# A change to a kernel

A Trainium2 kernel in raw Bass. Each change is traced through the code before it is run; then its result is given, and at the end why.

## The inputs

From the reference program:

~~~python
kernel_name = 'mk_adaln_ffn_d2_seqx_r8_23f270'
~~~

The reference program's inputs, by name, type and shape:

~~~text
x: float32 [2, 512, 128]
cond_1024: float32 [2, 128]
mask_Bx1x1xS_ff0: float32 [2, 1, 1, 512]
L0_cond_c_attn_w: float32 [128, 384]
L0_cond_c_attn_b: float32 [384]
L0_cond_c_proj_w: float32 [128, 128]
L0_cond_c_proj_b: float32 [128]
L0_cond_uk_w: float32 [128, 128]
L0_cond_uk_b: float32 [128]
L0_cond_uv_w: float32 [128, 128]
L0_cond_uv_b: float32 [128]
L0_ffn_expert_tokens: float32 [8, 128]
L0_ffn_W1: float32 [8, 128, 512]
L0_ffn_b1: float32 [8, 512]
L0_ffn_W2: float32 [8, 512, 512]
L0_ffn_b2: float32 [8, 512]
L0_ffn_W3: float32 [8, 512, 128]
L0_ffn_b3: float32 [8, 128]
L1_cond_weight: float32 [1, 128, 128, 1]
L1_ffn_gate_w: float32 [128, 8]
L1_ffn_c_fc: float32 [8, 128, 512]
L1_ffn_fc_bias: float32 [8, 1, 512]
L1_ffn_c_proj: float32 [8, 512, 128]
L1_ffn_proj_bias: float32 [8, 1, 128]
~~~

## The kernel

This version passes the check below. Parts that the changes do not touch are left out, as marked.

~~~python
from contextlib import ExitStack
import concourse.bass as bass
from concourse import mybir
ALU = mybir.AluOpType
ACT = mybir.ActivationFunctionType
F32 = mybir.dt.float32
BF16 = mybir.dt.bfloat16
F16 = mybir.dt.float16
I32 = mybir.dt.int32
U32 = mybir.dt.uint32
AX_X = mybir.AxisListType.X
P = 128
B, S, D = 2, 512, 128
R = S // P
H, HD = 16, 8
G = 4
NG = H // G
KC = S // P
# ... lines 19 to 62 left out
def score_units():
    out = []
    for kc in range(KC):
# ... lines 66 to 73 left out
def build(nc, x, cond, mask, attn_w, attn_b, proj_w, proj_b, uk_w, uk_b, uv_w, uv_b,
          et, W1, b1, W2, b2, W3, b3, l1w, gate_w, c_fc, fc_b, c_proj, pr_b, out):
    ctx = ExitStack()
    with ctx:
# ... lines 78 to 81 left out
        q_rows_d = [dram(f"q_rows{b}", (ROWS, H, S), BF16) for b in range(B)]
        k_rows_d = [dram(f"k_rows{b}", (ROWS, H, IMG + S), BF16) for b in range(B)]
# ... lines 84 to 90 left out
        with ExitStack() as pre:
            early = sb("early", [P, 4, H, 32], F32, pre)
            hsel, place, onec, vplace = (early[:, n] for n in range(4))
            k32 = sb("k32", [P, B, IMG + S], F32, pre)
            xT = sb("xT", [P, B, S], F32, pre)
            q32 = sb("q32", [P, B, S], F32, pre)
# ... lines 97 to 102 left out
            vb_bc = sb("vb_bc", [P, D], F32, pre)
# ... lines 104 to 114 left out
        ident = sb("ident", [P, P])
# ... lines 116 to 121 left out
        wc_sb = sb("wc_sb", [P, B, P])
        wcT_sb = sb("wcT_sb", [P, B, P])
# ... lines 124 to 157 left out
        with ExitStack() as at:
# ... lines 159 to 167 left out
            on_sb = sb("on_sb", [P, 2, H, HD], F32, at)
            mA = sb("mA", [P, B, KC, H], F32, at)
# ... lines 170 to 173 left out
            nrm = sb("nrm", [P, B, 8], F32, at)
            causal_a = sb("causal_a", [P, P], BF16, at)
            hmask = sb("hmask", [P, H], F32, at)
            head_of = sb("head_of", [P, H], F32, at)
            v_sb = sb("v_sb", [P, B, KC, H, HD + 1], F32, at)
            vimg = sb("vimg", [P, B], F32, at)
            kimg_bd = sb("kimg_bd", [P, B, H], F32, at)
            vimg_bd = sb("vimg_bd", [P, B, H, 32], F32, at)
            simg = sb("simg", [P, B, KC, H], F32, at)
            negm = sb("negm", [P, KC, G], F32, at)
            mr = sb("mr", [P, KC, G], F32, at)
            mp = sb("mp", [P, KC, 3, G], BF16, at)
            rden = sb("rden", [P, H], F32, at)
# ... lines 187 to 246 left out
        (x_in, rows_in, wqkv_in, uk_in, cond_in, mask_in, misc_in, b3_in, w_hi, w_lo, prb_in,
         zero_out, zero0_out) = sems(
            "x_in rows_in wqkv_in uk_in cond_in mask_in misc_in b3_in w_hi w_lo prb_in "
# ... lines 250 to 252 left out
        pool_step, dve_step, act_step, ident_ready, consts, zeroed = sems(
            "pool_step dve_step act_step ident_ready consts zeroed")
        (xT_done, xT_ready, cols_done, cols_ready, img_done, qkv_done, qkv_ready, hi_ready,
         mid_ready, parts_ready, v_done, v_ready, simg_done, simg_ready, vimg_done, vimg_ready,
         var_ready, sqrt_ready, wc_ready, wcT_done, wcT_ready, mask_ready, kbd_ready, vplace_ready) = sems(
            "xT_done xT_ready cols_done cols_ready img_done qkv_done qkv_ready hi_ready "
            "mid_ready parts_ready v_done v_ready simg_done simg_ready vimg_done vimg_ready "
            "var_ready sqrt_ready wc_ready wcT_done wcT_ready mask_ready kbd_ready vplace_ready")
# ... lines 261 to 291 left out
            def step(ins):
                nonlocal steps
                steps += 1
                ins.then_inc(stepped, 1)
                eng.wait_ge(stepped, steps)
            return step
        groups = B * NG
        def a_pieces(n):
            out = [("score", n, t, hp) for t in range(KC) for hp in range(G // 2)] if n < groups else []
# ... lines 301 to 305 left out
        def b_pieces():
            out = [[] for _ in range(groups + 1)]
            for c in range(groups * KC + 1):
                n, kc = divmod(c, KC)
                if c < groups * KC:
                    units = ([0] if kc == 0 else []) + chunk_units(kc)
                    out[n] += [("s", n, k) for k in units]
                if c:
                    out[n] += [("pv", *divmod(c - 1, KC))]
# ... lines 315 to 336 left out
        def bank(n):
            return pair[n // 2][:, n % 2, :] if n < 4 else single[n - 4][:, :]
# ... lines 339 to 348 left out
        def chunk_of(w):
            n, k = divmod(w, NU)
            return n * KC + UNITS[k][0]
# ... lines 352 to 374 left out
        def _(sp):
# ... lines 376 to 387 left out
            for to, source, signal in (
                    (vb_bc[:, :], attn_b[2 * D:3 * D].partition_broadcast(P), cond_in),
                    (mask_sb[:, :], mask.rearrange("b i j s -> (b i j) s"), mask_in),
                    (lw_sb, l1w.rearrange("a o i c -> (a o) (i c)"), cond_in),
                    (cond_bc[:, 0, :], cond[0].partition_broadcast(P), cond_in),
                    (cond_bc[:, 1, :], cond[1].partition_broadcast(P), cond_in),
# ... lines 394 to 488 left out
        def _(pool):
# ... lines 490 to 494 left out
            step(pool.memset(ident[:, :], 0.0))
            pool.affine_select(out=ident[:, :], in_=ident[:, :], compare_op=ALU.not_equal, fill=1.0, base=0,
# ... lines 497 to 510 left out
            step(pool.affine_select(out=hmask[:, :], in_=hmask[:, :], compare_op=ALU.is_ge, fill=0.0,
                                    base=0, pattern=[[-HD, H]], channel_multiplier=1))
            step(pool.affine_select(out=hmask[:, :], in_=hmask[:, :], compare_op=ALU.is_ge, fill=0.0,
                                    base=HD - 1, pattern=[[HD, H]], channel_multiplier=-1))
            pool.tensor_copy(hsel[:, :, 0], hmask[:, :])
            pool.affine_select(out=place[:, :, 0:HD], in_=place[:, :, 0:HD], compare_op=ALU.not_equal,
                               fill=1.0, base=0, pattern=[[-HD, H], [-1, HD]], channel_multiplier=1)
            at_one = onec[:, :, HD].rearrange("p (g j) -> p g j", j=G)
# ... lines 519 to 531 left out
            last.then_inc(consts, 1)
# ... lines 533 to 596 left out
            for i in range(NB):
# ... lines 598 to 605 left out
                if i == LEAD + E // 2 + 1:
# ... lines 607 to 609 left out
                    pool.iota(free_row[:, :], [[P, CHUNKS]], base=FREE1, channel_multiplier=1, **any_f
                              ).then_inc(consts, 1)
# ... lines 612 to 658 left out
        def _(act):
# ... lines 660 to 663 left out
            for t, col in ((qr, 1), (kr, 2)):
# ... lines 665 to 667 left out
                if col == 1:
                    act.wait_ge(wqkv_in, 16)
                    act.copy(wqk[:, :, :].rearrange("p i (d h) -> p i d h", h=H),
# ... lines 671 to 673 left out
                    act.copy(rows_own[own, :].rearrange("p (d h) -> p d h", h=H), by_dim(rows_sb[own, :])
# ... lines 675 to 682 left out
            for n in range(2 * B):
                b, i = divmod(n, 2)
                w = IMG + S if i else S
                src = k32[:, b, :] if i else q32[:, b, :]
                act.wait_ge(qkv_ready, n + 1)
                act.copy(part[:, n, 0, 0:w], src).then_inc(hi_ready, 1)
                act.wait_ge(mid_ready, n + 1)
                act.copy(part[:, n, 1, 0:w], res[:, i, 0:w]).then_inc(act_step, 1)
            act.wait_ge(var_ready, 1)
            act.activation(nrm[:, :, 2], nrm[:, :, 1], ACT.Sqrt).then_inc(sqrt_ready, 1)
# ... lines 693 to 696 left out
            act.activation(warm[:, 0:1], ident[:, 0:1], ACT.Exp)
            act.wait_ge(parts_ready, 2 * B)
            for piece in schedule:
# ... lines 700 to 707 left out
                if k == 0:
                    if n >= 2:
                        act.wait_ge(pv_done, (n - 2) * KC + 1)
# ... lines 711 to 719 left out
            act.wait_ge(pv_done, groups * KC)
# ... lines 721 to 748 left out
            act.activation(warm[:, 1:2], ident[:, 0:1], ACT.Gelu)
# ... lines 750 to 769 left out
            for b in range(B):
                act.wait_ge(xcT_done, b + 1)
                act.copy(xcT[:, b].rearrange("p r n -> p (r n)"), bank(XC_BANKS[b][1])).then_inc(xcT_ready, 1)
                act.wait_ge(xc_done, b + 1)
                act.copy(sent[:, b, 0, :, 0:D], bank(XC_BANKS[b][0]).rearrange("p (r d) -> p r d", d=D)
# ... lines 775 to 778 left out
            def copy_product(e):
# ... lines 780 to 782 left out
                act.copy(tgT[:, e % 2, 0, :], bank(0)[:, 0:CAP]).then_inc(tgT_hi, 1)
                act.wait_ge(early_done, 2 * e + 2)
                act.copy(tgT[:, e % 2, 1, :], bank(1)[:, 0:CAP]).then_inc(tgT_ready, 1)
# ... lines 786 to 810 left out
        def _(pe):
            mm, tr = pe.matmul, pe.transpose
            pe.wait_ge(ident_ready, 1)
            pe.wait_ge(x_in, 16)
            for b in range(B):
                for r in range(R):
                    ins = tr(bank(b)[:, r * P:(r + 1) * P], x_sb[:, b, r, :], ident[:, :])
                ins.then_inc(xT_done, 1)
            pe.wait_ge(rows_in, 16 * 9)
            pe.wait_ge(uk_in, 32)
            tr(bank(2)[:, 0:N_ROWS], rows_sb[0:N_ROWS, :], ident[0:N_ROWS, 0:N_ROWS])
            own = slice(ROW_QK, ROW_UK + 1)
            pe.wait_ge(own_ready, 1)
            tr(bank(2)[:, own], rows_own[own, :], ident[own, own])
            tr(bank(2)[:, P:2 * P], uk_sb, ident[:, :])
            tr(bank(2)[:, 2 * P:3 * P], uv_sb, ident[:, :]).then_inc(cols_done, 1)
            pe.wait_ge(xT_ready, 1)
            pe.wait_ge(wqk_ready, 1)
            mm(bank(4), wqk[:, 0, :], xT[:, 0, :], start=True, stop=True).then_inc(qkv_done, 1)
            mm(bank(5), wqk[:, 1, :], xT[:, 0, :], start=True, stop=True).then_inc(qkv_done, 1)
            pe.wait_ge(cols_ready, 1)
            mm(bank(3)[:, 0:B], ukT, cols[:, ROW_IMG:ROW_IMG + B], start=True, stop=True)
            mm(bank(3)[:, B:2 * B], uvT, cols[:, ROW_IMG:ROW_IMG + B], start=True, stop=True
               ).then_inc(img_done, 1)
            pe.wait_ge(xT_ready, 2)
            mm(bank(6), wqk[:, 0, :], xT[:, 1, :], start=True, stop=True).then_inc(qkv_done, 1)
            mm(bank(7), wqk[:, 1, :], xT[:, 1, :], start=True, stop=True).then_inc(qkv_done, 1)
            for b in range(B):
                for kc in range(KC):
# ... lines 840 to 870 stand in the diff
                if n < SLOTS:
                    pe.wait_ge(masked, 48)
                pe.wait_ge(qk_in[n % SLOTS], 32 if n < SLOTS else 32 + 96)
                n_keys = (t + 1) * P
                for i in range(2):
                    j = 2 * hp + i
                    to = a_bank(("score", n, t, hp))[:, i, :]
                    mm(to[:, 0:n_keys], qr[:, n % SLOTS, j, t * P:(t + 1) * P],
                       kr[:, n % SLOTS, j, IMG:IMG + n_keys], start=True, stop=False)
                    ins = mm(to[:, t * P:n_keys], identb[:, :], causal_a[:, :], start=False, stop=True)
                return ins
# ... lines 882 to 887 stand in the diff
                    pe.wait_ge(max_in[n % SLOTS], 48 * (n // SLOTS + 1))
                    for j in range(G):
                        ins = mm(to[32 * j:32 * (j + 1), :], kr[:, n % SLOTS, j, 0:IMG], qr[:, n % SLOTS, j, :],
                                 start=True, stop=True, tile_position=(0, 32 * j))
                    return ins
                kc, heads, j0 = UNITS[k - 1]
                width = S - kc * P
                for i in range(heads):
                    ins = mm(to[:, i * width:(i + 1) * width],
                             kr[:, n % SLOTS, j0 + i, IMG + kc * P:IMG + (kc + 1) * P],
                             qr[:, n % SLOTS, j0 + i, kc * P:], start=True, stop=True, skip_group_check=True)
                return ins
            def values(n, kc):
                b, g = divmod(n, NG)
                pe.wait_ge(cut_ready, p_index(n, chunk_units(kc)[-1]) + 1)
                if kc == 0:
                    pe.wait_ge(exp_done, s_index(n, 0) + 1)
                    if n:
                        pe.wait_ge(o_ready, n)
                    mm(bank(7), vimg_bd[:, b, g * G:(g + 1) * G, :].rearrange("p h c -> p (h c)"),
                       pimg[:, n % 2, :], start=True, stop=False, skip_group_check=True)
                width = S - kc * P
                for k in chunk_units(kc):
                    _, heads, j0 = UNITS[k - 1]
                    w = p_index(n, k)
                    for i in range(heads):
                        j = j0 + i
                        ins = mm(bank(7)[32 * j:32 * j + HD + 1, kc * P:], v_sb[:, b, kc, g * G + j, :],
                                 p_ring[:, w % P_RING, i * width:(i + 1) * width], start=False,
                                 stop=(kc == KC - 1), tile_position=(0, 32 * j), skip_group_check=True)
                return ins
            for piece in schedule:
                kind, *arg = piece
                if kind == "s":
                    second_scores(*arg).then_inc(s_done, 1)
                    continue
                if kind == "pv":
                    values(*arg).then_inc(pv_done, 1)
# ... lines 926 to 929 left out
                if kind == "score":
                    ins = score(*arg)
                elif kind == "maxT":
                    pe.wait_ge(m_parts, arg[0] + 1)
                    to = to.bitcast(BF16)
                    for t in range(KC):
                        ins = tr(to[0:3 * G, t * P:(t + 1) * P], mp[:, t, :, :].rearrange("p m h -> p (m h)"),
                                 identb[:, :])
                elif kind == "on":
                    b, r = arg
                    pe.wait_ge(o_ready, (b + 1) * NG)
                    for g in range(NG):
                        ins = tr(to[:, g * P:(g + 1) * P], o_sb[:, (b * NG + g) % O_RING, r::R], ident[:, :])
                elif kind == "onT":
                    b, r = arg
                    pe.wait_ge(a_used, a_at[("on", b, r)] + 1)
                    ins = tr(to[:, 0:P], on_sb[:, r % 2].rearrange("p h d -> p (h d)"), ident[:, :])
                elif kind == "aT":
                    b, = arg
                    pe.wait_ge(misc_in, 32)
                    pe.wait_ge(a_used, a_at[("onT", b, R - 1)] + 1)
                    ins = mm(to, proj_sb[:, :], onT[:, :, :].rearrange("p r q -> p (r q)"), start=True, stop=True)
                elif kind == "a":
                    b, = arg
                    pe.wait_ge(a_used, a_at[("aT", b)] + 1)
                    for r in range(R):
                        ins = tr(to[:, r * P:(r + 1) * P], aT[:, r, :], ident[:, :])
                elif kind == "route":
                    b, = arg
                    pe.wait_ge(a_used, a_at[("aT", b)] + 1)
                    for r in range(R):
                        ins = mm(to[:, r * E:(r + 1) * E], aT[:, r, :], cols[:, ROW_ET:ROW_ET + E],
                                 start=True, stop=True)
                elif kind == "count":
                    b, = arg
                    pe.wait_ge(cnt_ready, b + 1)
                    ins = mm(to[:, 0:E], tri[:, :], cntb[:, 0, b, :], start=True, stop=(b == 0))
                    for b_ in range(b):
                        ins = mm(to[:, 0:E], onesb[:, :], cntb[:, 0, b_, :], start=False, stop=(b_ == b - 1))
                else:
                    for b in range(B):
                        ins = mm(to[:, 0:E], onesb[:, :], cntb[:, 0, b, :], start=(b == 0), stop=(b == B - 1))
                ins.then_inc(a_done, 1)
            def gather_x(i):
                if i:
                    pe.wait_ge(xgT_ready, i)
                for part in range(2):
                    for q in range(B * R):
                        pe.wait_ge(marked, i * B * R + q + 1)
                        b, r = divmod(q, R)
                        ins = mm(bank(0)[:, part * P:(part + 1) * P],
# ... lines 981 to 983 left out
            def transpose_x(i):
# ... lines 985 to 988 left out
                for q in range(2):
                    ins = tr(to[:, q * P:(q + 1) * P], xg[:, s, q * D:(q + 1) * D], identh[:, :])
                ins.then_inc(tx_done, 1)
            def first_layer(i, e):
# ... lines 993 to 996 left out
                for m in range(HC):
                    for n, (wq, xq) in enumerate(PRODUCTS):
                        ins = mm(bank(1 + s)[:, m * P:(m + 1) * P], w1_all[wq][:, bass.ds(e * HID + m * P, P)],
                                 xgT[:, s, xq, :], start=(n == 0), stop=(n == len(PRODUCTS) - 1))
                ins.then_inc(mm1_done, 1)
            def second_layer(i, e):
# ... lines 1003 to 1006 left out
                for k in range(HC):
                    for n, (wq, hq) in enumerate(PRODUCTS):
                        ins = mm(bank(3), h1[:, s, hq, k * P:(k + 1) * P], w2_sb[k][wq][:, bass.ds(e * HID, HID)],
                                 start=(k == 0 and n == 0), stop=(k == HC - 1 and n == len(PRODUCTS) - 1))
                ins.then_inc(mm2_done, 1)
            def transpose_z(i):
# ... lines 1013 to 1015 left out
                for m in range(HC):
                    ins = tr(bank(4)[:, m * P:(m + 1) * P], z32[:, m * P:(m + 1) * P], ident[:, :])
                ins.then_inc(tz_done, 1)
            def third_layer(i, e):
# ... lines 1020 to 1023 left out
                for k in range(HC):
                    for n, (wq, hq) in enumerate(PRODUCTS):
                        ins = mm(bank(5)[:, 0:D], h2[:, s, hq, k * P:(k + 1) * P],
# ... lines 1027 to 1032 left out
            pe.wait_ge(w_lo, PAIRS)
            first_layer(0, 0)
            gather_x(2)
            first_layer(1, 1)
            of = list(range(LEAD))
            for i in range(NB):
                if i < LEAD and i % 2 == 0:
                    pe.wait_ge(w_lo, second_ready(i // 2))
                second_layer(i, of[i])
                if i + 3 < NB and i + 3 >= len(of):
                    if i + 3 == LEAD:
                        pe.wait_ge(tab_ready, 1)
                    of += table(mybir.EngineType.PE, 0, i + 3, 1)
                if i == 0:
                    first_layer(2, of[2])
                    transpose_z(0)
                    continue
                if i == 1:
                    pe.wait_ge(w_lo, LAST_PAIR)
                    third_layer(0, of[0])
                    transpose_x(GATHERED)
                    transpose_z(1)
                    first_layer(GATHERED, of[GATHERED])
                    transpose_x(GATHERED + 1)
                    continue
                if i + 2 < NB:
                    first_layer(i + 2, of[i + 2])
                if i + 3 < NB:
# ... lines 1061 to 1066 stand in the diff
                for b in range(B):
                    for r in range(R):
                        ins = mm(bank(6 + b)[:, r * D:(r + 1) * D], onehot_back[n][:, b, r, :],
                                 y_sb[:, (NSTORED + n) % 2, :], start=(n == 0 and r == 0),
                                 stop=(n == 1), skip_group_check=True)
                    ins.then_inc(back_spread, 1)
            spread_back(0)
            third_layer(NB - 1, of[NB - 1])
            spread_back(1)
            def logits(b):
                pe.wait_ge(xcT_ready, b + 1)
                for r in range(R):
# ... lines 1079 to 1084 stand in the diff
                    ins = mm(bank(XC_BANKS[b][1])[:, r * D:(r + 1) * D], x_sb[:, b, r, :], wcT_sb[:, b, :],
                             start=True, stop=True)
                ins.then_inc(xcT_done, 1)
                for r in range(R):
                    ins = mm(bank(XC_BANKS[b][0])[:, r * D:(r + 1) * D], wcT_sb[:, b, :], x_sb[:, b, r, :],
                             start=True, stop=True)
                ins.then_inc(xc_done, 1)
                logits(b)
            c1 = cntb[:, :, :, :].rearrange("p k b e -> p (k b) e")
            for n in range(2 * B):
                if n < 2:
                    pe.wait_ge(cnt1_ready, n + 1)
                to = bank(7)[:, n * E:(n + 1) * E]
                ins = mm(to, tri[:, :], c1[:, n, :], start=True, stop=(n == 0))
                for before in range(n):
                    ins = mm(to, onesb[:, :], c1[:, before, :], start=False, stop=(before == n - 1))
            ins.then_inc(rank1_done, 1)
            def gather(e):
                for part, (parts_made, bank_read) in enumerate(((xc_hi, tgT_hi), (xc_lo, tgT_ready))):
                    pe.wait_ge(parts_made, B)
                    if e:
                        pe.wait_ge(bank_read, e)
                    for q in range(B * R):
                        pe.wait_ge(onehot_ready, e * B * R + q + 1)
                        b, r = divmod(q, R)
                        ins = mm(bank(part)[:, 0:CAP], xc16[part][:, b, r * D:(r + 1) * D], onehot[e % 2][:, q, :],
                                 start=(q == 0), stop=(q == B * R - 1))
                    ins.then_inc(early_done, 1)
            def chunk_ids():
                pe.wait_ge(split_slots, 2)
                for n in range(2 * B * R):
                    ins = mm(bank(5)[:, 0:CHUNKS], within16[:, n, :], chunk16[:, n, :], start=(n == 0),
                             stop=(n == 2 * B * R - 1))
                ins.then_inc(id_done, 1)
            def transpose_t(e):
# ... lines 1120 to 1124 left out
                for c, at, end, to in own_chunks(e):
                    ins = tr(bank(e % 2)[:, to:to + end - at], tg[at:end, (e - EARLY) // 2, c, :],
                             ident[at:end, at:end])
                ins.then_inc(tt_done, 1)
            def hidden(e):
                pe.wait_ge(fc_lo, 2 * e + 2)
                pe.wait_ge(tgT_ready, e + 1)
                for c in range(HC):
# ... lines 1133 to 1135 left out
                    for i, (wq, xq) in enumerate(PRODUCTS):
                        ins = mm(bank(FC_BANKS[c])[:, 0:CAP], fc16[wq][e][:, c * P:(c + 1) * P],
                                 tgT[:, e % 2, xq, :], start=(i == 0), stop=(i == len(PRODUCTS) - 1))
                    ins.then_inc(fc_done, 1)
            def project(e):
# ... lines 1141 to 1143 left out
                for t, (_, at, end, to) in enumerate(own_chunks(e)):
                    for c in range(HC):
                        for i, (wq, hq) in enumerate(PRODUCTS):
                            ins = mm(bank(4 + e % 2)[at:end, t * D:(t + 1) * D],
# ... lines 1148 to 1167 left out
        def _(dve):
            step = stepper(dve, dve_step)
            tt, ts, copy = dve.tensor_tensor, dve.tensor_scalar, dve.tensor_copy
# ... lines 1171 to 1173 left out
            dve.tensor_reduce(head_of[:, :], ident[:, :].rearrange("p (d h) -> p h d", h=H), AX_X, ALU.add)
            for b in range(B):
                dve.wait_ge(xT_done, b + 1)
                copy(xT[:, b, :].rearrange("d (p r) -> d r p", r=R),
                     bank(b).rearrange("d (r p) -> d r p", r=R)).then_inc(xT_ready, 1)
            dve.wait_ge(cols_done, 1)
            copy(cols[:, :], bank(2)[:, 0:N_ROWS])
            copy(ukT.rearrange("p (d h) -> p d h", h=H), by_dim(bank(2)[:, P:2 * P]))
            copy(uvT, bank(2)[:, 2 * P:3 * P]).then_inc(cols_ready, 1)
            dve.wait_ge(cols_ready, 1)
            def qkv(n):
                b, i = divmod(n, 2)
                dve.wait_ge(qkv_done, n + 1)
                if i == 0:
                    ts(q32[:, b, :], bank(4 + n), cols[:, ROW_QK:ROW_QK + 1], SM_SCALE, ALU.add, ALU.mult
                       ).then_inc(qkv_ready, 1)
                else:
                    ts(k32[:, b, IMG:], bank(4 + n), cols[:, ROW_QK + 1:ROW_QK + 2], None, ALU.add
                       ).then_inc(qkv_ready, 1)
            def residue(n):
                b, i = divmod(n, 2)
                w = IMG + S if i else S
                src = k32[:, b, :] if i else q32[:, b, :]
                dve.wait_ge(hi_ready, n + 1)
                tt(res[:, i, 0:w], src, part[:, n, 0, 0:w], ALU.subtract).then_inc(mid_ready, 1)
            def last_part(n):
                b, i = divmod(n, 2)
                w = IMG + S if i else S
                dve.wait_ge(act_step, n + 1)
                tt(part[:, n, 2, 0:w], res[:, i, 0:w], part[:, n, 1, 0:w], ALU.subtract
                   ).then_inc(parts_ready, 1)
            qkv(0)
            dve.wait_ge(img_done, 1)
            dve.memset(k32[:, :, 0:IMG], 0.0)
            step(ts(vimg[:, :], bank(3)[:, B:2 * B], cols[:, ROW_UV:ROW_UV + 1], None, ALU.add))
            step(ts(k32[:, :, 0], bank(3)[:, 0:B], cols[:, ROW_UK:ROW_UK + 1], None, ALU.add))
            qkv(1)
            residue(0)
            dve.wait_ge(consts, 1)
            for b in range(B):
                ins = ts(kimg_bd[:, b, :], head_of[:, :], k32[:, b, 0:1], None, ALU.mult)
            ins.then_inc(kbd_ready, 1)
            last_part(0)
            residue(1)
            ts(vplace, place, vimg[:, 0:1], None, ALU.mult).then_inc(vplace_ready, 1)
# ... lines 1219 to 1263 stand in the diff
                    dve.wait_ge(zero0_out, 16 * N_ZERO0)
                dve.wait_ge(w_hi, n + 1)
                _, (hi, lo) = w_tile(n)
                dve.scalar_tensor_tensor(out=lo, in0=w_ring[n % W_RING][:, :], scalar=W_UP, in1=hi,
                                         op0=ALU.mult, op1=ALU.subtract).then_inc(w_lo, 1)
            def maxima(n, first, last):
                b, g = divmod(n, NG)
                mine = slice(g * G, (g + 1) * G)
                if first == 0:
                    dve.wait_ge(a_used, a_at[("score", n, KC - 1, G // 2 - 1)] + 1)
                    if n:
                        dve.wait_ge(a_done, a_at[("maxT", n - 1)] + 1)
                for at_step in range(first, last):
                    if at_step == 0:
                        step(tt(mr[:, :, :], mA[:, b, :, mine], simg[:, b, :, mine], ALU.max))
                    elif at_step == 1:
                        step(ts(negm[:, :, :], mr[:, :, :], -1.0, None, ALU.mult))
                    elif at_step == 2:
                        step(copy(mp[:, :, 0, :], negm[:, :, :]))
                    elif at_step == 3:
                        step(tt(mr[:, :, :], negm[:, :, :], mp[:, :, 0, :], ALU.subtract))
                    elif at_step == 4:
                        step(copy(mp[:, :, 1, :], mr[:, :, :]))
                    else:
                        tt(mp[:, :, 2, :], mr[:, :, :], mp[:, :, 1, :], ALU.subtract).then_inc(m_parts, 1)
            def choose(b):
                for r in range(R):
                    ins = dve.max(top_v[:, b, r, :], lg[:, b, r, :])
                step(ins)
                for r in range(R):
                    ins = dve.max_index(top_i[:, b, r, :], top_v[:, b, r, :], lg[:, b, r, :])
                step(ins)
                step(copy(top_f[:, b, :, 0:2], top_i[:, b, :, 0:2]))
                for k in range(2):
                    ins = tt(oh[:, k, b], iota_e[:, :, :], top_f[:, b, :, k:k + 1].broadcast_to([P, R, E]),
                             ALU.is_equal)
                step(ins)
            for piece in schedule:
                kind, *arg = piece
# ... lines 1303 to 1308 stand in the diff
                    if kc == KC - 1:
                        dve.wait_ge(pv_done, (n + 1) * KC)
                        if n >= O_RING:
                            dve.wait_ge(a_done, a_at[("on", (n - O_RING) // NG, R - 1)] + 1)
                        copy(o_sb[:, n % O_RING, :], bank(7)).then_inc(o_ready, 1)
                    continue
                if piece in (("aT", B - 1), ("route", B - 1)):
                    low_part(W3_FIRST + (kind == "route"))
                dve.wait_ge(a_done, a_at[piece] + 1)
                got = a_bank(piece)
                flat = got[:, 0, :]
                if kind == "score":
                    n, t, hp = arg
                    b, g = divmod(n, NG)
                    dve.tensor_reduce(mA[:, b, t, g * G + 2 * hp:g * G + 2 * hp + 2],
                                      got[:, :, 0:(t + 1) * P], AX_X, ALU.max).then_inc(a_used, 1)
                    if n and t == 0:
                        maxima(n - 1, 3 * hp, 3 * hp + 3)
                    if (n, t, hp) == (groups - 1, KC - 1, G // 2 - 1):
                        maxima(n, 0, 6)
                elif kind == "maxT":
                    n, = arg
                    if n >= 2:
                        dve.wait_ge(max_in[(n - 2) % SLOTS], 48 * ((n - 2) // SLOTS + 1))
                    copy(mrow[:, n % 2, :], flat.bitcast(BF16)[0:3 * G, 0:S]).then_inc(a_used, 1)
                elif kind == "on":
                    b, r = arg
                    view = flat.rearrange("p (h c) -> p h c", c=32)
                    dve.wait_ge(a_used, a_at[piece])
                    step(dve.reciprocal(rden[:, :], view[:, :, HD]))
                    tt(on_sb[:, r % 2], view[:, :, 0:HD],
                       rden[:, :].rearrange("p (h o) -> p h o", o=1).broadcast_to([P, H, HD]), ALU.mult
                       ).then_inc(a_used, 1)
                elif kind == "onT":
                    b, r = arg
                    copy(onT[:, r, :], flat[:, 0:P]).then_inc(a_used, 1)
                elif kind == "aT":
                    b, = arg
                    ts(aT[:, :, :].rearrange("p r q -> p (r q)"), flat, cols[:, ROW_PROJ:ROW_PROJ + 1], None,
                       ALU.add).then_inc(a_used, 1)
                elif kind == "a":
                    b, = arg
                    parts, again = (sent[:, b, k].bitcast(F16) for k in range(2))
                    got_a = flat.rearrange("p (r d) -> p r d", r=R)
                    step(ts(parts[:, :, 0:D], got_a, IN_UP, None, ALU.mult))
# ... lines 1354 to 1357 left out
                    copy(again[:, :, 0:2 * D], parts[:, :, 0:2 * D])
                elif kind == "route":
                    b, = arg
                    copy(lg[:, b].rearrange("p r e -> p (r e)"), flat[:, 0:R * E]).then_inc(a_used, 1)
                    dve.wait_ge(a_used, a_at[piece] + 1)
                    choose(b)
                    step(tt(ohsum[:, b], oh[:, 0, b], oh[:, 1, b], ALU.add))
                    step(dve.tensor_reduce(cnt[:, 0, b, :], ohsum[:, b].rearrange("p r e -> p e r"), AX_X,
                                           ALU.add))
                    copy(cntb[:, 0, b, :], cnt[:, 0, b, :]).then_inc(cnt_ready, 1)
                elif kind == "count":
                    b, = arg
                    tt(rank[:, 0, b, 0, :], flat[:, 0:E], base0[:, :], ALU.add).then_inc(a_used, 1)
                    dve.wait_ge(a_used, a_at[piece] + 1)
                    for r in range(1, R):
                        step(tt(rank[:, 0, b, r, :], rank[:, 0, b, r - 1, :], ohsum[:, b, r - 1, :], ALU.add))
                    for k in range(2):
                        ins = tt(pick[:, k, b], oh[:, k, b], rank[:, 0, b], ALU.mult)
                    step(ins)
                    step(dve.tensor_reduce(slot_f[:, :, b, :], pick[:, :, b], AX_X, ALU.add))
                    copy(slot0[:, :, b, :], slot_f[:, :, b, :]).then_inc(slot_ready, 1)
                else:
                    tot = flat[0:1, 0:E]
                    tt(nbge[:, :, :], tcut[:, :, :],
# ... lines 1382 to 1384 left out
            def block_table():
# ... lines 1386 to 1388 left out
                step(tt(ended[:, :, :], cumb[0:1, :].rearrange("p (o e) -> p o e", o=1).broadcast_to(wide),
                        bidx[:, :, :], ALU.is_le))
                step(tt(endblk[:, :, :], ended[:, :, :],
# ... lines 1392 to 1394 left out
                step(tt(tabf[:, 2, :], bidx[:, :, 0], tabf[:, 1, :], ALU.subtract))
                step(dve.scalar_tensor_tensor(out=tabf[:, 2, :], in0=tabf[:, 0, :], scalar=float(LEAD),
                                              in1=tabf[:, 2, :], op0=ALU.is_lt, op1=ALU.add))
                step(ts(tabf[:, 3, :], tabf[:, 2, :], float(P), None, ALU.mult))
                step(dve.scalar_tensor_tensor(out=tabf[:, 4, :], in0=tabf[:, 0, :], scalar=float(SLOTS0),
                                              in1=tabf[:, 3, :], op0=ALU.mult, op1=ALU.add))
                ts(tab[:, 0, LEAD:], tabf[:, 0, LEAD:], float(E - 1), None, ALU.min)
                ts(tab[:, 1, LEAD:], tabf[:, 4, LEAD:], float(E * SLOTS0), None, ALU.min
                   ).then_inc(tab_ready, 1)
            def places_of(to, ids):
                step(copy(to[:, 0], ids))
                step(ts(to[:, 1], to[:, 0], float(B * S), float(-B * S), ALU.is_gt, ALU.mult))
                step(tt(to[:, 0], to[:, 0], to[:, 1], ALU.add))
# ... lines 1408 to 1413 left out
            def mark_x(i):
                for q in range(B * R):
                    b, r = divmod(q, R)
                    ts(onehot0[:, i, q, :], slot_no[:, 0:P], sel[:, b, r, i:i + 1], None, ALU.is_equal
                       ).then_inc(marked, 1)
            def copy_lead(i):
# ... lines 1420 to 1422 left out
                copy(xgT[:, i % 2].rearrange("p q n -> p (q n)"), bank(0)[:, 0:2 * P]).then_inc(xgT_ready, 1)
            def copy_x(i):
# ... lines 1425 to 1427 left out
                copy(id_all[:, i:i + 1], xg[:, s, 2 * D:].bitcast(I32))
                copy(xgT[:, s].rearrange("p q n -> p (q n)"), bank(0).bitcast(F16)[:, 0:2 * P]
                     ).then_inc(xgT_ready, 1)
            def copy_z(i):
# ... lines 1432 to 1434 left out
                copy(z32[:, :], bank(3)).then_inc(z_copied, 1)
            def split_1(i):
# ... lines 1437 to 1440 left out
                ts(h1[:, s, 0, :], h32[:, 0], IN_UP, None, ALU.mult).then_inc(hi1_ready, 1)
# ... lines 1442 to 1444 left out
            def split_2(i):
# ... lines 1446 to 1449 left out
                ts(h2[:, s, 0, :], h32[:, 1], IN_UP, None, ALU.mult).then_inc(hi2_ready, 1)
# ... lines 1451 to 1453 left out
            def result(i, e):
# ... lines 1455 to 1458 left out
                if GATHERED - 1 <= i < NSTORED:
                    dve.wait_ge(xgT_ready, i + 1)
                    copy(id_now[:, s:s + 1], id_all[:, i:i + 1])
# ... lines 1462 to 1469 left out
            step(tt(by_row, by_row, base0[:, :].rearrange("p (o e) -> p o e", o=1).broadcast_to([P, B * R, E]),
# ... lines 1471 to 1483 left out
            for i in range(NB):
                if i == GATHERED - 1:
                    dve.wait_ge(lead_in, 16 * GATHERED)
                    copy(id_all[:, i:i + 1], xg_lead[:, i, 2 * D:].bitcast(I32)).then_inc(id_copied, 1)
                    dve.wait_ge(id_copied, 1)
                copy_z(i)
                if i >= len(of):
                    if i == LEAD:
                        dve.wait_ge(tab_ready, 1)
                    of += table(mybir.EngineType.DVE, 0, i, 1)
                if i == 1:
                    result(0, of[0])
                    copy_x(GATHERED)
                    split_2(1)
                    split_1(GATHERED)
                    copy_x(GATHERED + 1)
                    low_part(LAST_PAIR)
                    continue
                if 2 <= i < NB - 3:
                    copy_x(i + 3)
                if i + 2 < NB:
                    split_1(i + 2)
                if i:
                    result(i - 1, of[i - 1])
                split_2(i)
                if i == 2:
                    block_table()
                if i >= 3 and i - 2 + LAST_PAIR < W_TILES:
# ... lines 1512 to 1517 stand in the diff
                    dve.wait_ge(places, 1)
                if NSTORED - 1 <= i < NB - 1:
                    n = i - NSTORED + 1
                    ts(onehot_back[n], place_no, place_id[:, 0, n:n + 1], None, ALU.is_equal
                       ).then_inc(back_marked, 1)
            result(NB - 1, of[NB - 1])
            for b in range(B):
                dve.wait_ge(back_in[b], 32)
                for k in range(2):
                    step(dve.scalar_tensor_tensor(out=x_sb[:, b], in0=back[:, k, b], scalar=0.5,
                                                  in1=x_sb[:, b], op0=ALU.mult, op1=ALU.add))
                dve.wait_ge(back_spread, B + b + 1)
                for r in range(R):
                    dve.scalar_tensor_tensor(out=x_sb[:, b, r, :], in0=bank(6 + b)[:, r * D:(r + 1) * D],
                                             scalar=0.5, in1=x_sb[:, b, r, :], op0=ALU.mult, op1=ALU.add
                                             ).then_inc(x1_ready, 1)
            def choices(b):
                dve.wait_ge(lg_done, b + 1)
                step(copy(lg[:, b].rearrange("p r e -> p (r e)"), bank(2 + b)[:, 0:R * E]))
                choose(b)
                step(dve.tensor_reduce(cnt[:, :, b, :], oh[:, :, b].rearrange("p k r e -> p k e r"), AX_X,
                                       ALU.add))
                copy(cntb[:, :, b, :], cnt[:, :, b, :]).then_inc(cnt1_ready, 1)
            def ranks():
                sets = "p k b r e -> p (k b) r e"
                rank_s = rank[:, :, :, :, :].rearrange(sets)
                oh_s = oh[:, :, :, :, :].rearrange(sets)
                dve.wait_ge(rank1_done, 1)
                step(copy(rank_s[:, :, 0, :], bank(7)[:, 0:2 * B * E].rearrange("p (q e) -> p q e", e=E)))
                for r in range(1, R):
                    step(tt(rank_s[:, :, r, :], rank_s[:, :, r - 1, :], oh_s[:, :, r - 1, :], ALU.add))
                step(tt(pick[:, :, :, :, :].rearrange("p k b r e -> p (k b r) e"),
# ... lines 1550 to 1554 left out
            tt(ohsum[:, :, :, :], oh[:, 0], oh[:, 1], ALU.add)
            step(tt(sel[:, :, :, :], pick[:, 0], pick[:, 1], ALU.add))
            step(tt(sel[:, :, :, :], sel[:, :, :, :], ohsum[:, :, :, :], ALU.add))
            def split_slot_numbers():
# ... lines 1559 to 1561 left out
                ts(flat(lost), flat(rank_f), float(CAP), float(DROPPED), ALU.is_ge, ALU.mult)
# ... lines 1563 to 1566 left out
                step(tt(flat(slot1), flat(slot_f), flat(lost), ALU.add))
                ts(at_chunk[:, 0, :], flat(slot1), P - 1, None, ALU.bitwise_and)
                step(ts(at_chunk[:, 1, :], flat(slot1), P.bit_length() - 1, None, ALU.arith_shift_right))
                copy(at_chunk_f[:, 1, :], at_chunk[:, 1, :])
                step(ts(at_chunk_f[:, 0, :], at_chunk[:, 0, :], 1.0, None, ALU.add))
                for n in range(2 * B * R):
                    ins = ts(within16[:, n, :], slot_no[:, 0:P], at_chunk_f[:, 0, n:n + 1], None, ALU.is_equal)
                ins.then_inc(split_slots, 1)
                wide = [P, 2 * B * R, CHUNKS]
                step(tt(chunk16, chunk_no[:, :].rearrange("p (o c) -> p o c", o=1).broadcast_to(wide),
                        at_chunk_f[:, 1, :].rearrange("p (n o) -> p n o", o=1).broadcast_to(wide), ALU.is_equal))
                tt(chunk16, chunk16, flat(token_id).rearrange("p (n o) -> p n o", o=1).broadcast_to(wide),
                   ALU.mult).then_inc(split_slots, 1)
            def row_numbers():
                dve.wait_ge(id_done, 1)
                ids = bank(5)[:, 0:CHUNKS]
                ts(is_second[:, :], ids, float(B * S), float(-B * S), ALU.is_gt, ALU.mult)
                step(ts(is_free[:, :], ids, 0.0, None, ALU.is_equal))
                tt(row1[:, :], is_second[:, :], ids, ALU.add).then_inc(row1_ready, 1)
                step(tt(is_free[:, :], is_free[:, :], free_row[:, :], ALU.mult))
                tt(id1[:, :], is_free[:, :], ids, ALU.add).then_inc(id1_ready, 1)
            def mark(e):
                if e >= 2:
                    dve.wait_ge(early_done, 2 * (e - 1))
                for q in range(B * R):
                    b, r = divmod(q, R)
                    ts(onehot[e % 2][:, q, :], slot_no[:, :], sel[:, b, r, e:e + 1], None, ALU.is_equal
                       ).then_inc(onehot_ready, 1)
            def copy_t(e):
# ... lines 1596 to 1598 left out
                step(ts(tgT[:, e % 2, 0, :], bank(e % 2)[:, 0:CAP], IN_UP, None, ALU.mult))
# ... lines 1600 to 1623 left out
            tt(dl[:, :, :], top_v[:, :, :, 0], top_v[:, :, :, 1], ALU.subtract).then_inc(dl_ready, 1)
# ... lines 1625 to 1631 left out
            for e in range(E):
# ... lines 1633 to 1636 left out
                if e == 0:
                    dve.wait_ge(consts, 2)
# ... lines 1639 to 1641 left out
                    ts(p_sb[:, 0], th[:, :, :], 0.5, 0.5, ALU.mult, ALU.add)
                    ts(p_sb[:, 1], th[:, :, :], -0.5, 0.5, ALU.mult, ALU.add).then_inc(p_ready, 1)
# ... lines 1644 to 1651 left out
            for b in range(B):
# ... lines 1653 to 1659 left out
                tt(x_sb[:, b], x_sb[:, b], back[:, 1, b], ALU.add).then_inc(r_ready, 1)
# ... lines 1661 to 1683 left out
~~~

## The check

Each version is built for the chip and then run in the instruction-level simulator with its race detector on. The run must end, and the outputs must be finite and agree with the reference within bounds. A version can fail by a data race, a semaphore race, a deadlock, NaN or inf, wrong values, a read of memory that it has not written, or a refusal by the build. The simulator fills memory that was never written with NaN and refuses most reads of bytes that still belong to an earlier tile.

## Change 1, to the kernel above

~~~diff
--- before.py
+++ after.py
@@ -840,31 +840,27 @@
                     ins = mm(bank(b)[:, kc * P:(kc + 1) * P], xT[:, b, kc * P:(kc + 1) * P],
                              wqkv[:, 2 * D:3 * D], start=True, stop=True)
                 ins.then_inc(v_done, 1)
-            pe.wait_ge(consts, 1)
-            for b in range(B):
+            def place_value(b):
                 pe.wait_ge(vplace_ready, b + 1)
                 for g in range(NG):
-                    ins = mm(bank(3)[:, g * P:(g + 1) * P],
+                    ins = mm(bank(5)[:, g * P:(g + 1) * P],
                              hsel[:, g * G:(g + 1) * G, :].rearrange("p h c -> p (h c)"),
                              vplace[:, g * G:(g + 1) * G, :].rearrange("p h c -> p (h c)"),
                              start=True, stop=True)
                 ins.then_inc(vimg_done, 1)
+            pe.wait_ge(consts, 1)
+            pe.wait_ge(qkv_ready, 2)
+            place_value(0)
             pe.wait_ge(kbd_ready, 1)
             for b in range(B):
                 pe.wait_ge(qkv_ready, 2 * b + 1)
                 for t in range(KC):
                     at_c = (b * KC + t) * H
-                    ins = mm(bank(2)[:, at_c:at_c + H], q32[:, b, t * P:(t + 1) * P], kimg_bd[:, b, :],
+                    ins = mm(bank(4)[:, at_c:at_c + H], q32[:, b, t * P:(t + 1) * P], kimg_bd[:, b, :],
                              start=True, stop=True)
             ins.then_inc(simg_done, 1)
-            pe.wait_ge(wc_ready, 1)
-            pe.wait_ge(vimg_ready, B)
-            for b in range(B):
-                ins = tr(bank(3)[:, b * P:(b + 1) * P], wc_sb[:, b, :], ident[:, :])
-            ins.then_inc(wcT_done, 1)
+            place_value(1)
             pe.wait_ge(v_ready, B)
-            pe.wait_ge(simg_ready, 1)
-            pe.wait_ge(wcT_ready, 1)
             pe.wait_ge(qkv_ready, 2 * B)
             def score(n, t, hp):
                 b, g = divmod(n, NG)
@@ -882,6 +878,9 @@
             def second_scores(n, k):
                 v = s_index(n, k)
                 to = bank(4 + v % 3)
+                if v == 0:
+                    pe.wait_ge(simg_ready, 1)
+                    pe.wait_ge(vimg_ready, B)
                 if v >= 3:
                     pe.wait_ge(exp_done, v - 2)
                 if k == 0:
@@ -1061,6 +1060,11 @@
                     transpose_x(i + 3)
                 transpose_z(i)
                 third_layer(i - 1, of[i - 1])
+                if i == 3:
+                    pe.wait_ge(wc_ready, 1)
+                    for b in range(B):
+                        ins = tr(bank(7)[:, b * P:(b + 1) * P], wc_sb[:, b, :], ident[:, :])
+                    ins.then_inc(wcT_done, 1)
             def spread_back(n):
                 pe.wait_ge(back_marked, n + 1)
                 pe.wait_ge(y_ready, NSTORED + n + 1)
@@ -1079,6 +1083,7 @@
                     ins = mm(bank(2 + b)[:, r * E:(r + 1) * E], xcT[:, b, r, :], gate_sb[:, :], start=True,
                              stop=True)
                 ins.then_inc(lg_done, 1)
+            pe.wait_ge(wcT_ready, 1)
             for b in range(B):
                 for r in range(R):
                     pe.wait_ge(x1_ready, b * R + r + 1)
@@ -1219,45 +1224,52 @@
             qkv(2)
             last_part(1)
             qkv(3)
-            dve.wait_ge(cond_in, 64)
-            for b in range(B):
+            def condition(b):
                 step(dve.scalar_tensor_tensor(out=wc_sb[:, b, :], in0=lw_sb, scalar=float(D) ** -0.5,
                                               in1=cond_bc[:, b, :], op0=ALU.mult, op1=ALU.mult))
                 step(dve.tensor_tensor_reduce(out=sq_sb, in0=wc_sb[:, b, :], in1=wc_sb[:, b, :], scale=1.0,
                                               scalar=0.0, op0=ALU.mult, op1=ALU.add,
                                               accum_out=nrm[:, b, 0:1]))
-            ts(nrm[:, :, 1], nrm[:, :, 0], 1e-8, None, ALU.add).then_inc(var_ready, 1)
+            residue(2)
+            dve.wait_ge(cond_in, 64)
             for b in range(B):
                 dve.wait_ge(v_done, b + 1)
                 tt(v_sb[:, b, :, :, 0:HD], bank(b).rearrange("p (k h d) -> p k h d", k=KC, h=H),
                    vb_bc[:, :].rearrange("p (o h d) -> p o h d", o=1, h=H).broadcast_to([P, KC, H, HD]),
                    ALU.add).then_inc(v_ready, 1)
+            last_part(2)
+            residue(3)
             dve.wait_ge(vimg_done, 1)
-            tt(vimg_bd[:, 0], bank(3).rearrange("p (h c) -> p h c", c=32), onec, ALU.add
+            tt(vimg_bd[:, 0], bank(5).rearrange("p (h c) -> p h c", c=32), onec, ALU.add
                ).then_inc(vimg_ready, 1)
             ts(vplace, place, vimg[:, 1:2], None, ALU.mult).then_inc(vplace_ready, 1)
-            residue(2)
-            last_part(2)
-            residue(3)
             last_part(3)
+            condition(0)
+            dve.wait_ge(simg_done, 1)
+            copy(simg[:, :, :, :].rearrange("p b t h -> p (b t h)"), bank(4)[:, 0:B * KC * H]
+                 ).then_inc(simg_ready, 1)
+            condition(1)
+            ts(nrm[:, :, 1], nrm[:, :, 0], 1e-8, None, ALU.add).then_inc(var_ready, 1)
             dve.wait_ge(vimg_done, 2)
-            tt(vimg_bd[:, 1], bank(3).rearrange("p (h c) -> p h c", c=32), onec, ALU.add
+            tt(vimg_bd[:, 1], bank(5).rearrange("p (h c) -> p h c", c=32), onec, ALU.add
                ).then_inc(vimg_ready, 1)
-            dve.wait_ge(sqrt_ready, 1)
-            step(dve.reciprocal(nrm[:, :, 3], nrm[:, :, 2]))
-            step(tt(nrm[:, :, 4], nrm[:, :, 3], nrm[:, :, 3], ALU.mult))
-            step(tt(nrm[:, :, 5], nrm[:, :, 4], nrm[:, :, 1], ALU.mult))
-            step(ts(nrm[:, :, 6], nrm[:, :, 5], -0.5, 1.5, ALU.mult, ALU.add))
-            step(tt(nrm[:, :, 7], nrm[:, :, 6], nrm[:, :, 3], ALU.mult))
-            for b in range(B):
-                ins = ts(wc_sb[:, b, :], wc_sb[:, b, :], nrm[:, b, 7:8], None, ALU.mult)
-            ins.then_inc(wc_ready, 1)
-            dve.wait_ge(simg_done, 1)
-            copy(simg[:, :, :, :].rearrange("p b t h -> p (b t h)"), bank(2)[:, 0:B * KC * H]
-                 ).then_inc(simg_ready, 1)
-            dve.wait_ge(wcT_done, 1)
-            copy(wcT_sb[:, :, :].rearrange("p b i -> p (b i)"), bank(3)[:, 0:B * P]).then_inc(wcT_ready, 1)
             dve.wait_ge(simg_ready, 1)
+            def normalise(at_step):
+                if at_step == 0:
+                    dve.wait_ge(sqrt_ready, 1)
+                    step(dve.reciprocal(nrm[:, :, 3], nrm[:, :, 2]))
+                elif at_step == 1:
+                    step(tt(nrm[:, :, 4], nrm[:, :, 3], nrm[:, :, 3], ALU.mult))
+                elif at_step == 2:
+                    step(tt(nrm[:, :, 5], nrm[:, :, 4], nrm[:, :, 1], ALU.mult))
+                elif at_step == 3:
+                    step(ts(nrm[:, :, 6], nrm[:, :, 5], -0.5, 1.5, ALU.mult, ALU.add))
+                elif at_step == 4:
+                    step(tt(nrm[:, :, 7], nrm[:, :, 6], nrm[:, :, 3], ALU.mult))
+                elif at_step == 5:
+                    for b in range(B):
+                        ins = ts(wc_sb[:, b, :], wc_sb[:, b, :], nrm[:, b, 7:8], None, ALU.mult)
+                    ins.then_inc(wc_ready, 1)
             def low_part(n):
                 if n == W3_FIRST - 1:
                     dve.wait_ge(zero_out, 16 * N_CLEAR)
@@ -1303,6 +1315,8 @@
                 if kind == "s":
                     if s_index(*arg) in low_at:
                         low_part(low_at.index(s_index(*arg)))
+                    if arg[0] == 1:
+                        normalise(arg[1])
                     continue
                 if kind == "pv":
                     n, kc = arg
@@ -1512,6 +1526,9 @@
                     low_part(i - 2 + LAST_PAIR)
                 if SPLIT_AT <= i < SPLIT_AT + 2 * E:
                     low_weights(i - SPLIT_AT)
+                if i == 4:
+                    dve.wait_ge(wcT_done, 1)
+                    copy(wcT_sb[:, :, :].rearrange("p b i -> p (b i)"), bank(7)[:, 0:B * P]).then_inc(wcT_ready, 1)
                 if i == NSTORED - 2:
                     dve.wait_ge(xgT_ready, NB)
                     places_of(place_id[:, :, 0:2], id_all[:, NSTORED:NB])
~~~

### Trace

1. Hunks in order.
- PE pre-attention: `place_value(b)` writes bank 5 (was 3) and is split around the simg matmuls, which now go to bank 4 (was 2). A wait `qkv_ready` 2 is added. The wc transposes and the waits `wc_ready`, `vimg_ready` B, `simg_ready` and `wcT_ready` leave this place.
- `second_scores`: at v == 0, waits `simg_ready` 1 and `vimg_ready` B.
- PE FFN loop: at i == 3, wait `wc_ready`, two transposes into bank 7, `wcT_done`.
- PE before the xc loop: wait `wcT_ready` 1.
- DVE setup: `condition(b)` becomes a function run later; residue and last_part calls move; simg is copied from bank 4; `normalise(at_step)` is defined.
- DVE schedule: `normalise(arg[1])` on "s" pieces with n == 1.
- DVE FFN loop: at i == 4, wait `wcT_done`, copy bank 7 to `wcT_sb`.

2. Are banks 4 and 5 free for the new matmuls? Bank 4 is read by `qkv(0)` and bank 5 by `qkv(1)`; each read increments `qkv_ready`. PE does `pe.wait_ge(qkv_ready, 2)` before `place_value(0)`, and the simg matmuls follow it. The two reads are finished. Bank 4 receives 2*4*16 = 128 columns, within 512. Bank 5 receives 4*128 = 512 fp32, exactly 2 KiB.

3. Does `place_value(1)` overwrite bank 5, or read `vplace`, too soon? It waits for `vplace_ready` 2. DVE increments that on `ts(vplace, ..., vimg[:, 1:2]...)`, queued behind the `tt(vimg_bd[:, 0], bank(5)...)` read. The Trainium skill's engine pages call the VectorE queue strict FIFO and say that a next op does not start until the pipe empties, with held and unheld cases. The later write starts after a further DVE instruction has completed, so the bank 5 read is behind it. The overwrite of `vplace` follows `dve.wait_ge(vimg_done, 1)`, so PE has finished with batch 0.

4. Could setup deadlock? DVE by hand: `last_part(0)`, `residue(1)`, `vplace_ready` 1, then `qkv(2)` (`qkv_done` 3), `last_part(1)` (`act_step` 2), `qkv(3)`. PE issues its four qkv matmuls and the v matmuls before any new wait.
- `residue(2)` needs `hi_ready` 3; ACT gives it after `qkv_ready` 3. `last_part(2)` needs `act_step` 3, which ACT gives after `mid_ready` 3. `residue(3)` needs `hi_ready` 4, after `qkv_ready` 4.
- `vimg_done` 1 needs `consts`, `qkv_ready` 2 and `vplace_ready` 1, all earlier on DVE. `simg_done` needs `kbd_ready` and `qkv_ready` 3, also earlier. `vimg_done` 2 needs `vplace_ready` 2, given before DVE waits for it.
- ACT then waits `var_ready`, which DVE gives without needing ACT beyond `act_step` 4. No cycle appears.

5. Is `res` reused safely with the moved calls? `residue(2)` rewrites `res[:, 0]`. ACT's read of it for n = 0 has `act_step` 1, waited in `last_part(0)`; that call's own read on DVE comes before `qkv(2)`, whose `qkv_ready` 3 ACT waits for before it gives the `hi_ready` 3 that `residue(2)` needs. `residue(3)` rewrites `res[:, 1]` after `last_part(1)` likewise. `last_part(2)` between them touches row 0 only.

6. `cond_in` 64 is still waited before the first `vb_bc` use, and `condition` runs after it. The four shown transfers on that semaphore total 64, covering `lw_sb` and both `cond_bc` rows. Inside `condition` every op goes through `step`, so `nrm[:, :, 0]` is complete before the `1e-8` add.

7. What did the removed PE waits protect? Scores start after `v_ready` B (banks 0 and 1 read) and `qkv_ready` 4.
- Bank 2's last setup reader is the cols copies, ended by `cols_ready`, which PE waited for. Bank 3's readers are the two `step(ts(...bank(3)...))`, complete before `qkv(1)` and hence before `qkv_ready` 2.
- `second_scores` uses `bank(4 + v % 3)`. v = 0 writes bank 4 and waits `simg_ready`; v = 1 writes bank 5 after the same `vimg_ready` 2 wait; v = 2 writes bank 6, read by `qkv(2)`, covered by `qkv_ready` 4.
- `values` reads `vimg_bd` after the v = 0 wait and writes bank 7, read by `qkv(3)`.
- The v = 0 wait cannot block the producer: DVE reaches `vimg_ready` 2 before entering the schedule.
- DVE's `simg` use in `maxima` keeps `dve.wait_ge(simg_ready, 1)`.

8. Could a later tenant of the setup memory now write before `onec`, `lw_sb` or `cond_bc` is read? The lines placing later tensors and their loads are left out. Of the printed chain, `s_done` comes only after `vimg_ready` 2, which follows both `condition` calls and both `onec` reads in the DVE queue. Early scores feed DVE reductions, behind those same reads. No printed writer gets ahead.

9. Do all six normalise steps run? Heads per unit suggest four one-head units for kc = 0 and four for kc = 1 (widths 512 and 384), two for kc = 2, one for kc = 3: NU = 11, with unit 0 besides. The constants are left out, though `("s", n, k)` for kc = 0 and 1 alone gives k = 0 to 8, in order. k = 0 waits `sqrt_ready`; ACT does the Sqrt before its schedule, after `var_ready`. Steps 0 to 4 are stepped; step 5 scales `wc_sb` and increments `wc_ready`. `nrm[:, :, 1]`'s write is behind `var_ready`, hence behind `sqrt_ready`. k = 6 and above falls through every branch.

10. Is bank 7 free at PE i = 3? Its attention reader is `copy(o_sb..., bank(7)).then_inc(o_ready, 1)`; the last "on" pieces wait `o_ready` 8. The printed FFN layers use banks 0, 1 + s, 3, 4 and 5. The transposes write 256 columns of fp32 from `wc_sb` after `wc_ready`, with `ident` allocated outside the phase stacks.

11. Does i = 4 on DVE meet it in time, and does the next writer wait? PE's i = 3 work needs DVE results from earlier blocks; DVE at i = 4 first runs `copy_z(4)`, whose matmul is issued in PE's i = 4, behind the transposes. No cycle. The next bank 7 writer, `spread_back(0)`, waits `back_marked` 1, which DVE gives for i ≥ NSTORED - 1. That is later in the DVE order than i = 4, as the name's use near NB implies; the constant is left out, but even i = 4 itself places the copy earlier in the body. Its r = 0 matmul for b = 1 has `start`, clearing the bank's bits, so transpose leftovers are not accumulated.

12. `wcT_sb` is first read in the xc loop, now behind `pe.wait_ge(wcT_ready, 1)`, one increment from the i = 4 copy. All semaphores in the changed lines keep one producer and monotone counts.

13. Weighing: no fault follows from the printed lines. The riskiest new access is the bank 4/5 reuse by second scores, closed by `pe.wait_ge(simg_ready, 1)` and `pe.wait_ge(vimg_ready, B)` at v == 0. Next is bank 7 at i = 3, closed by `o_ready` before and `back_marked` after. The remaining doubt is left-out memory sharing. The forecast is a pass.

Verdict before the run: it passes the check (chance of passing: 86 in 100).

### Result

The version passed the check. It also gave the right result on a Trainium2 chip.

## Why change 1 passed

A near version failed with a data race:

~~~text
RaceCondition: Single-core race (core 0)
READ(vb_bc) without proper synchronization with prior op WRITE(vb_bc) that updates cond_in to 16, but this READ only waited on cond_in >= 0. The prior op is SDMA packets on HWDGE queue of SP (qSPDynamicHW) engines 0,1,2,3,4,5,6,7,8,9,10,11,12,13,14,15 (#10 on engine 0).
Prior Instruction I-62 :  SP DMACopy out=[dt.float32@vb_bc_set:[[128, 128], [1, 128]]] in=[dt.float32@in_L0_cond_c_attn_b_dram_set+256:[[0, 128], [1, 128]]] queue=qSPDynamicHW mode=Copy oob_is_err=True cce_op=AluOpType.bypass single_packet=False ant_dge_precooked=True  update:S[cond_in]+=16
[cut]
~~~

From that version to this one:

~~~diff
--- before.py
+++ after.py
@@ -1226,6 +1226,4 @@
             qkv(3)
             def condition(b):
-                if b == 0:
-                    dve.wait_ge(cond_in, 64)
                 step(dve.scalar_tensor_tensor(out=wc_sb[:, b, :], in0=lw_sb, scalar=float(D) ** -0.5,
                                               in1=cond_bc[:, b, :], op0=ALU.mult, op1=ALU.mult))
@@ -1234,4 +1232,5 @@
                                               accum_out=nrm[:, b, 0:1]))
             residue(2)
+            dve.wait_ge(cond_in, 64)
             for b in range(B):
                 dve.wait_ge(v_done, b + 1)
~~~

The place where this most easily breaks is the first read of `vb_bc`, in `tt(v_sb[:, b, :, :, 0:HD], ...)`. SP loads `vb_bc` by a DMA that signals `cond_in`. Before the change, `dve.wait_ge(cond_in, 64)` stood right after `qkv(3)`, ahead of both the condition arithmetic and the `v_sb` adds. The change moves that arithmetic behind the adds, into `condition(b)`.

The near version carried the wait along, inside `condition` under `if b == 0:`. The adds then ran first. The message names exactly this pair: the read of `vb_bc` "only waited on cond_in >= 0", against the DMA write that "updates cond_in to 16". The passing version puts the wait after `residue(2)`, before the `v_sb` loop. It still precedes `condition(0)`, so `lw_sb` and `cond_bc` are covered too.

The rule: put a wait for the DMA's full increment ahead of a compute read of DMA data. It stands in the message and in the Trainium skill's DMA page, which adds that DMAs sharing a semaphore can fill each other's counts. Four printed transfers share `cond_in`, so 4 × 16 = 64 means all have landed.

The reused banks hold through `simg_ready` and `vimg_ready` at v == 0, and bank 7 through `wcT_done` and `back_marked`.

The trace in hindsight. Step 6 decided it: it counted four transfers to 64 and placed the wait before the first `vb_bc` use, the very line whose misplacement raced in the near version. Step 13 ranked the bank reuse as riskier. 

Steps 8, 9 and 11 leaned on left-out lines: the sharing of setup memory, the `UNITS` table, and `NSTORED` and the FFN waits. Step 12's "All semaphores" also reaches past the printed lines. The pass shows that in this kernel none of these doubts led to a failure in the simulator; the separate chip run gave the right result.

To carry over. When a block that holds a DMA wait is turned into a function and run later, list every other reader that the wait covered, and check that each still has a wait for the full count ahead of it.
